# A change to a kernel

A Trainium2 kernel in raw Bass. Each change is traced through the code before it is run; then its result is given, and at the end why.

## The inputs

From the reference program:

~~~python
kernel_name = 'mk_prb_d2_jaxref_r8_184e05'
~~~

The reference program's inputs, by name, type and shape:

~~~text
L0_attn_h_t: float32 [8, 1024, 128]
L0_attn_W_DQ: float32 [128, 32]
L0_attn_b_DQ: float32 [32]
L0_attn_W_UQ: float32 [32, 1024]
L0_attn_b_UQ: float32 [1024]
L0_attn_W_DKV: float32 [128, 32]
L0_attn_b_DKV: float32 [32]
L0_attn_W_UK: float32 [32, 1024]
L0_attn_b_UK: float32 [1024]
L0_attn_W_UV: float32 [32, 1024]
L0_attn_b_UV: float32 [1024]
L0_attn_W_QR: float32 [32, 256]
L0_attn_b_QR: float32 [256]
L0_attn_W_KR: float32 [128, 32]
L0_attn_b_KR: float32 [32]
L0_attn_W_O: float32 [1024, 128]
L0_attn_b_O: float32 [128]
L0_ffn_router_w: float32 [8, 128]
L0_ffn_w_gate: float32 [8, 256, 128]
L0_ffn_w_up: float32 [8, 256, 128]
L0_ffn_w_down: float32 [8, 128, 256]
L1_attn_qkv_w: float32 [384, 128]
L1_attn_qkv_b: float32 [384]
L1_attn_proj_w: float32 [128, 128]
L1_attn_proj_b: float32 [128]
L1_ffn_router_weight: float32 [8, 128]
L1_ffn_router_bias: float32 [8]
L1_ffn_gate_up_proj: float32 [8, 512, 128]
L1_ffn_gate_up_proj_bias: float32 [8, 512]
L1_ffn_down_proj: float32 [8, 128, 256]
L1_ffn_down_proj_bias: float32 [8, 128]
~~~

## The kernel

This version passes the check below. Parts that the changes do not touch are left out, as marked.

~~~python
from contextlib import ExitStack
import numpy as np
import concourse.bass as bass
from concourse import mybir
F32 = mybir.dt.float32
F32R = mybir.dt.float32r
ALU = mybir.AluOpType
ACT = mybir.ActivationFunctionType
X = mybir.AxisListType.X
P = 128
BATCH = 8
SEQ = 1024
NT = SEQ // P
D = 128
BANK = 512
HALVES = SEQ // BANK
HQ = P // 2
STRIPS = slice(0, HQ), slice(HQ, P)
LN_EPS = 1e-5
H0, DK, DC, DR = 8, 128, 32, 32
KD = DC + DR
SCALE = 1.0 / float(np.sqrt(DK + DR))
QUAD = P // DC
QUADS = H0 // QUAD
# ... lines 25 to 54 left out
E, F = 8, 256
FH = F // P
# ... lines 57 to 59 left out
ALPHA, LIMIT = 1.702, 7.0
# ... lines 61 to 77 left out
DVE_STEPS_BEFORE = 2
GATE_SLOTS = 4
UNITS_EACH = FH * HALVES
CHUNKS = E * FH
CHUNK_SLOTS = 4
CHUNK = 2 * 2 * P
BLOCKS = (2 * SEQ + E * (P - 1)) // P
ROWS = BLOCKS * P
BLOCK_GROUPS = -(-BLOCKS // 4)
# ... lines 87 to 94 stand in the diff
    quad, s = divmod(w, PERIOD)
    if not 0 <= quad < QUADS or not QUERY_LEAD <= s < QUAD_STEPS:
# ... lines 97 to 103 left out
        self.sem, self.per, self.start = sem, per, start
    def at(self, b, k):
        return k if b is None else b.times(self.per) + (self.start + k)
# ... lines 107 to 111 left out
def two_layer_kernel(nc, ins, out):
    with ExitStack() as ctx:
        def sb(name, shape, dt=F32):
            return ctx.enter_context(nc.sbuf_tensor(name, shape, dt))
        def signal(name, per=0, start=0):
            return Signal(ctx.enter_context(nc.semaphore(name)), per, start)
# ... lines 118 to 126 left out
        key_base = xT_first[:, 0:BANK]
        shared = sb("shared", [P, 6 * SEQ], F32R)
        early_high, late_high = (shared[:, i * QUAD * BANK:(i + 1) * QUAD * BANK].rearrange("p (h c) -> p h c", h=QUAD)
                                 for i in (0, 2))
        key_low = sb("key_low", [P, QUAD, BANK], F32R)
        query_a = sb("query_a", [P, SEQ], F32R)
        query_b = sb("query_b", [P, SEQ], F32R)
        probs = sb("probs", [P, 3, SEQ])
# ... lines 135 to 142 left out
        x_high, x_low = shared[:, 0:SEQ], shared[:, SEQ:2 * SEQ]
        beta = o_latent[0:2 * H0, 0, :, :].rearrange("p n q -> p (n q)").rearrange("p (s c) -> p s c", s=2)
        beta_rows = nc.dram_tensor("beta_rows", (2, H0, 2, BANK), F32, kind="Internal").ap()
        def key_high(h):
# ... lines 147 to 155 stand in the diff
        tmp = room[:, 5 * SEQ:6 * SEQ].rearrange("p (n c) -> p n c", n=NT)
        v_comp = room[:, 6 * SEQ:7 * SEQ].rearrange("p (n c) -> p n c", n=NT)
        xT = [xT_first[:, :], room[:, 7 * SEQ:8 * SEQ]]
        q_normT = room[:, 7 * SEQ:8 * SEQ]
        heads_out, heads_outT = tmp, room[:, 6 * SEQ:7 * SEQ]
# ... lines 161 to 179 left out
        gate_wT = probs[0:E, 1, :]
        gate_bc = shared[:, 2 * SEQ:(2 + GATE_SLOTS) * SEQ].bitcast(F32).rearrange("p (s c) -> p s c", s=GATE_SLOTS)
# ... lines 182 to 188 stand in the diff
        pair_a, pair_b = (ffn[:, i, :].rearrange("p (n e j) -> p n e j", n=NT, e=E) for i in range(2))
        cmp_room = ffn[:, 2, 0:BLOCKS * E].rearrange("p (j e) -> p j e", e=E)
        block_s, block_h, block_hT = ([ffn_flat[:, (3 * i + s) * F:(3 * i + s + 1) * F] for s in range(3)] for i in range(3))
        y_pair = ffn_flat[:, 0:2 * SEQ].rearrange("p (k n d) -> p k n d", k=2, d=D)
        xs = ffn_flat[:, 6 * BANK:6 * BANK + ROWS].rearrange("p (j d) -> p j d", d=D)
# ... lines 194 to 197 left out
        w_res = sb("w_res", [P, E, 2, 2 * F], F32R)
        w_res_flat = w_res[:, :, :, :].rearrange("p e h c -> p (e h c)")
        chosen = sb("chosen", [P, NT + 1, E])
# ... lines 201 to 206 left out
        before = sb("before", [P, P])
        pool_spare = sb("pool_spare", [P, 2])
        steps_of_p = sb("steps_of_p", [P, NT])
        block_no = sb("block_no", [P, BLOCKS])
        x_rows = nc.dram_tensor("x_rows", (ROWS, D), F32, kind="Internal").ap()
        y_rows = nc.dram_tensor("y_rows", (ROWS, D), F32, kind="Internal").ap()
        xs_parts = [shared[:, 2 * SEQ + h * 2 * BANK:2 * SEQ + (h + 1) * 2 * BANK] for h in range(2)]
        ys = probs[:, :, :].rearrange("p a b -> p (a b)")[:, 0:ROWS].rearrange("p (j d) -> p j d", d=D)
        ident = sb("ident", [P, P])
# ... lines 216 to 218 left out
        earlier = sb("earlier", [P, E, E])
        w_absorb = sb("w_absorb", [P, H0, P])
        w_beta = sb("w_beta", [P, 2 * H0])
        b_dq = sb("b_dq", [P, 1])
        w_kq = sb("w_kq", [P, HALVES, P])
        b_k = sb("b_k", [P, 1])
        w_dkv = sb("w_dkv", [P, DC])
        b_dkv = sb("b_dkv", [P, DC])
        w_o = sb("w_o", [P, QUADS, D])
        b_o = sb("b_o", [P, D])
        w_down = [sb(f"w_down{l}", [P, E * FH, D]) for l in range(2)]
        w_down_flat = w_down[0][:, :, :].rearrange("p f d -> p (f d)")
        w_router = [sb(f"w_router{l}", [P, E]) for l in range(2)]
        b_router = sb("b_router", [P, E])
        b_gate = sb("b_gate", [P, E * FH])
        room_of_gate = sb("room_of_gate", [P, E * FH])
        silu_bias = sb("silu_bias", [P, 1])
        b_up = sb("b_up", [P, E * FH])
        b_down = sb("b_down", [E, D])
        w_qkv = sb("w_qkv", [P, 3 * D])
        b_qkv = sb("b_qkv", [P, 3 * D])
        w_proj = sb("w_proj", [P, D])
        b_proj = sb("b_proj", [P, D])
# ... lines 242 to 247 left out
        uq_T = prep(P, H0, DC + 1)
        uk_T = prep(P, H0, DC)
        uv_T = prep(P, H0, DC)
        wo_heads = prep(P, H0, D)
        b_uv = prep(P, H0)
        dq_T = prep(DC, D)
        q_rope = prep(DC + 1, H0, DR)
        b_o_in = prep(P, D)
        ps = ctx.enter_context(nc.psum_tensor("ps", [P, 8, BANK], F32))
# ... lines 257 to 259 left out
            return ps[:, turn_bank(t, c), :].rearrange("p (k q) -> p k q", k=NT)
        def half_of(t, c):
# ... lines 262 to 268 stand in the diff
        prep_act = signal("prep_act")
        x_loaded = signal("x_loaded", 16, start=16)
        x_taken = signal("x_taken", 1)
        y_stored = signal("y_stored", 16, start=1)
        dve_step = signal("dve_step", DVE_STEPS, start=DVE_STEPS_BEFORE)
        var_ready = signal("var_ready", 3, start=1)
        rstd_ready = signal("rstd_ready", 3, start=1)
# ... lines 276 to 282 left out
        beta_high = signal("beta_high", 1, start=1)
        beta_ready = signal("beta_ready", 1, start=1)
# ... lines 285 to 287 left out
        query_low = signal("query_low", 2, start=2)
# ... lines 289 to 292 left out
        low_zeroed = signal("low_zeroed")
# ... lines 294 to 311 left out
        res_high = signal("res_high")
        rows_zeroed = signal("rows_zeroed")
# ... lines 314 to 333 left out
        raw_in = [signal(f"raw_in{l}") for l in range(2)]
        prep_high = signal("prep_high")
        prep_low = signal("prep_low")
        parts_stored = [signal(f"parts_stored{i}") for i in range(len(W_PIECES))]
# ... lines 338 to 348 left out
        limits_ready = signal("limits_ready")
# ... lines 350 to 376 left out
        heads_ready = signal("heads_ready", 2)
        headsT_mm = signal("headsT_mm", 2)
# ... lines 379 to 420 stand in the diff
                             ).then_inc(w_loaded[f % CHUNK_SLOTS].sem, 16)
            def spread_queries(b):
                sp.wait_ge(query_low.sem, query_low.at(b, 2))
                for c, made in enumerate((slice(HQ, P), slice(0, HQ))):
# ... lines 425 to 427 left out
                    for strip in STRIPS:
                        sp.dma_start(query_b[strip.start:strip.start + DC, tokens].bitcast(F32),
                                     query_a[made.start:made.start + DC, tokens].bitcast(F32)).then_inc(query_in.sem, 16)
            def store_beta(b):
                sp.wait_ge(beta_ready.sem, beta_ready.at(b, 1))
                sp.dma_start(beta_rows.rearrange("s h t c -> (s h) t c"), beta).then_inc(beta_stored.sem, 16)
            def load_beta(quad):
                for c in range(2):
# ... lines 436 to 448 stand in the diff
                sp.wait_ge(x_taken.sem, x_taken.at(b, 1))
                sp.dma_start(x_in[:, :, :], ins["x"][bass.ds((index + 1) % BATCH, 1), :, :].rearrange("a (n p) d -> p (a n) d", p=P)
# ... lines 451 to 453 left out
                sp.dma_start(xs, x_rows[:, :].rearrange("(j p) d -> p j d", p=P)).then_inc(xs_loaded.sem, 16)
                sp.wait_ge(exp_done.sem, exp_done.at(b, NT * QUAD))
                load_beta(1)
                for q in range(BLOCK_GROUPS):
                    part = group_blocks(q)
                    sp.wait_ge(ys_ready.sem, ys_ready.at(b, q + 1))
                    sp.dma_start(y_rows[part[0] * P:(part[-1] + 1) * P, :].rearrange("(j p) d -> p j d", p=P),
                                 ys[:, part[0]:part[-1] + 1, :]).then_inc(ys_stored.sem, 16)
# ... lines 462 to 471 left out
                for f in range(CHUNK_SLOTS, CHUNKS + CHUNK_SLOTS):
# ... lines 473 to 481 left out
                    sp.wait_ge(gu_ready.sem, gu_ready.at(b, (f - CHUNK_SLOTS + 1) * HALVES))
# ... lines 483 to 488 left out
        def _(pool):
            nc.gpsimd.memset(minus_half[:, :], -0.5).then_inc(pool_consts.sem, 1)
            nc.gpsimd.memset(ident[:, :], 0.0).then_inc(pool_consts.sem, 1)
# ... lines 492 to 506 left out
                                    ).then_inc(pool_consts.sem, 1)
            nc.gpsimd.memset(before[:, :], 1.0).then_inc(pool_consts.sem, 1)
# ... lines 509 to 520 stand in the diff
                pool.wait_ge(y_stored.sem, y_stored.at(b, 0))
                pool.wait_ge(x_loaded.sem, x_loaded.at(b, 0))
                nc.gpsimd.tensor_tensor(x_mid[:, :, :], x_in[:, :, :],
                                        b_o[:, :].unsqueeze(1).to_broadcast([P, NT, D]), ALU.add
# ... lines 525 to 543 left out
                for u in range(UNITS):
# ... lines 545 to 554 left out
                    if u == FLOW_WEIGHTS[4]:
                        pool.wait_ge(inv_flow_ready.sem, inv_flow_ready.at(b, 1))
                        nc.gpsimd.tensor_tensor(heads(weighted[:, :, D:2 * D]), heads(flow_k),
                                                per_head(inv_flow[:, 1, :]), ALU.mult).then_inc(weighted_k.sem, 1)
# ... lines 559 to 563 left out
                    if u == FLOW_VALUES:
                        pool.wait_ge(flow_act.sem, flow_act.at(b, 2))
                        nc.gpsimd.tensor_tensor(heads(v_comp), heads(flow_v), per_head(source_exp), ALU.mult
                                                ).then_inc(v_ready.sem, 1)
        @block.scalar
# ... lines 569 to 579 stand in the diff
                    nc.scalar.copy(xT[l][:, c * BANK:(c + 1) * BANK], ps[:, bank + c, :]).then_inc(xT_ready.sem, 1)
            def router_exp(b, k):
# ... lines 582 to 584 left out
            def copy_gatesT(b):
                act.wait_ge(gateT_mm.sem, gateT_mm.at(b, 1))
                nc.scalar.copy(gate_wT, banks(4)[0:E, :]).then_inc(gateT_ready.sem, 1)
            def experts_out(b):
                for c in range(HALVES):
                    act.wait_ge(down_done.sem, down_done.at(b, UNITS))
                    nc.scalar.copy(y_T[:, c * BANK:(c + 1) * BANK], ps[:, 4 + c, :]).then_inc(yT_ready.sem, 1)
            def key_base_first(b):
                act.wait_ge(k_proj.sem, k_proj.at(b, 1))
# ... lines 594 to 602 stand in the diff
                                         bias=b_dq[rows, :]).then_inc(query_high.sem, 1)
            def head_round(b, h, bank, k):
# ... lines 605 to 617 stand in the diff
                b = Sequence(index)
                def split_high():
                    act.wait_ge(xT_ready.sem, xT_ready.at(b, 4))
                    nc.scalar.copy(x_high, xT[1]).then_inc(x_high_ready.sem, 1)
                def attention_step(w):
                    t = tile_of(w - T_LAG)
                    if t is not None:
# ... lines 625 to 627 left out
                        nc.scalar.copy(half_of(t, 0), half_turned(t, 0)).then_inc(low_copied.sem, 1)
                    g = group_at(w, SCALES_LAG)
                    if g is not None:
# ... lines 631 to 633 left out
                        nc.scalar.copy(scale_sb[:, g % 2, :], ps[:, 7, P:2 * P]).then_inc(scale_ready.sem, 1)
# ... lines 635 to 652 left out
                def tokens_high(q):
                    n = len(group_blocks(q)) * P
                    act.wait_ge(xsT_mm.sem, xsT_mm.at(b, q + 1))
                    nc.scalar.copy(xs_parts[0][:, q % 2 * BANK:q % 2 * BANK + n], ps[:, 2, 0:n]).then_inc(xs_high_ready.sem, 1)
                tokens_high(0)
                for j in range(BLOCKS + BLOCK_DOWN_LAG):
# ... lines 659 to 668 left out
                    if 0 <= i < BLOCKS:
# ... lines 670 to 672 left out
                        nc.scalar.copy(block_hT[i % 3], ps[:, 3 + i % 2, 0:F]).then_inc(hT_copied.sem, 1)
# ... lines 674 to 684 left out
                for u in range(UNITS):
                    act.wait_ge(gu_ready.sem, gu_ready.at(b, u + 1))
                    nc.scalar.activation(ffn_g[:, u % 3, :], ps[:, u % 2, :], ACT.Relu, scale=-1.0,
                                         bias=room_of_gate[:, u // HALVES:u // HALVES + 1]).then_inc(gate_lim.sem, 1)
# ... lines 689 to 700 left out
                    if u in (FLOW_SUMS2, FLOW_SUMS2 + 1):
                        c = u - FLOW_SUMS2
                        act.wait_ge(qnT_mm.sem, qnT_mm.at(b, c + 1))
                        nc.scalar.copy(q_normT[:, c * BANK:(c + 1) * BANK], ps[:, 6, :]).then_inc(qnT_ready.sem, 1)
# ... lines 705 to 709 left out
                    if u == FLOW_HEADS - 1:
                        for c in range(2):
                            act.wait_ge(headsT_mm.sem, headsT_mm.at(b, c + 1))
                            nc.scalar.copy(heads_outT[:, c * BANK:(c + 1) * BANK], ps[:, 6 + c, :]
                                           ).then_inc(headsT_ready.sem, 1)
                    if u == NEXT_KEYS:
# ... lines 716 to 722 stand in the diff
                experts_out(b)
                if index + 1 < BATCH:
                    for h in range(2, QUAD):
# ... lines 726 to 770 stand in the diff
                ins.then_inc(dve_step.sem, 1)
                dve.wait_ge(dve_step.sem, dve_step.at(b, count[0]))
# ... lines 773 to 784 left out
            def norm_apply(l, x, tiles):
                for n in tiles:
                    nc.vector.tensor_scalar(x_norm[l][:, n, :], x[:, n, :], mean_var[:, n, 0:1], rstd[:, n:n + 1],
                                            ALU.subtract, ALU.mult).then_inc(norm_ready.sem, 1)
            def key_base_second():
                dve.wait_ge(k_proj.sem, k_proj.at(b, 1))
# ... lines 791 to 799 stand in the diff
                rows, tokens = slice(KD * (1 - c) + DC, KD * (2 - c)), slice(c * BANK, (c + 1) * BANK)
                nc.vector.scalar_tensor_tensor(query_a[rows, tokens], ps[rows, 6 + c, :], b_dq[rows, :],
                                               query_a[rows, tokens].bitcast(F32), ALU.add, ALU.subtract
                                               ).then_inc(query_low.sem, 1)
            def head_rest(h, bank, k):
                dve.wait_ge(head_high.sem, head_high.at(b, k))
                for c in range(2):
                    rows = slice(2 * DC * c, 2 * DC * c + DC)
                    nc.vector.tensor_tensor(key_low[rows, h % QUAD, :], ps[rows, bank, :], key_high(h)[rows, :].bitcast(F32),
                                            ALU.subtract).then_inc(head_low.sem, 1)
            def take_latents(b, bank):
                dve.wait_ge(logits_mm.sem, logits_mm.at(b, 1))
                nc.vector.tensor_copy(logits_first[:, :, :].rearrange("p n e -> p (n e)"),
                                      ps[:, bank, NT * DC:NT * (DC + E)]).then_inc(logits_taken.sem, 1)
                dve.wait_ge(latent_mm.sem, latent_mm.at(b, 1))
                nc.vector.tensor_tensor(latent[:, :, :], ps[:, bank, 0:NT * DC].rearrange("p (n c) -> p n c", c=DC),
                                        b_dkv[:, :].unsqueeze(1).to_broadcast([P, NT, DC]), ALU.add
                                        ).then_inc(latent_ready.sem, 1)
            nc.vector.memset(spare[:, 1:2], 0.0).then_inc(y_added.sem, 1)
            dve.wait_ge(x_loaded.sem, 16)
            link(norm_stats(x_in, range(NT)), aggregates_next=True)
# ... lines 821 to 838 stand in the diff
                    return v.unsqueeze(2).to_broadcast([P, NT, E])
                def ranks(logits):
                    by_j = logits[:, :, :].unsqueeze(2).to_broadcast([P, NT, E, E])
                    by_e = logits[:, :, :].unsqueeze(3).to_broadcast([P, NT, E, E])
# ... lines 843 to 949 left out
                def experts_add(b):
                    for c in range(2):
                        dve.wait_ge(y_mm.sem, y_mm.at(b, c + 1))
                        nc.vector.tensor_tensor(
                            x_mid[:, 4 * c:4 * c + 4, :], x_mid[:, 4 * c:4 * c + 4, :],
                            ps[:, 6 + c, :].rearrange("p (n d) -> p n d", d=D), ALU.add).then_inc(y_added.sem, 1)
# ... lines 956 to 960 left out
                def attention_step(w):
                    g = group_at(w, SCALED_LAG)
                    if g is not None:
# ... lines 964 to 966 left out
                        nc.vector.tensor_tensor(o_latent[:, g // NT, g % NT, :], ps[:, 7, 0:P],
                                                scale_sb[:, g % 2, :], ALU.mult).then_inc(u_scaled.sem, 1)
# ... lines 969 to 990 left out
                    if COMBINE_STEP <= w < COMBINE_STEP + 2 * NT:
# ... lines 992 to 998 left out
                        nc.vector.scalar_tensor_tensor(x_mid[:, n, :], y_pair[:, choice, n, :],
                                                       (r_s1, r_s2)[choice][:, n:n + 1], x_mid[:, n, :],
                                                       ALU.mult, ALU.add).then_inc(combined.sem, 1)
# ... lines 1002 to 1037 left out
                def outputs(q):
                    part = group_blocks(q)
                    dve.wait_ge(ys_mm.sem, ys_mm.at(b, q + 1))
                    nc.vector.tensor_copy(ys[:, part[0]:part[-1] + 1, :].rearrange("p j d -> p (j d)"),
                                          ps[:, 5 + q % 2, 0:len(part) * D]).then_inc(ys_ready.sem, 1)
                assert next(route, "end") == "end" and next(place, "end") == "end"
                for j in range(BLOCKS + BLOCK_DOWN_LAG + 1):
# ... lines 1045 to 1048 left out
                    if j < BLOCKS:
# ... lines 1050 to 1052 left out
                        nc.vector.tensor_tensor(block_h[j % 3].rearrange("p (a c) -> p a c", a=FH),
                                                block_s[j % 3].rearrange("p (a c) -> p a c", a=FH),
                                                ps[:, j % 2, :].rearrange("p (a k c) -> p a k c", a=FH, k=2)[:, :, 1, :],
                                                ALU.mult).then_inc(block_done.sem, 1)
# ... lines 1057 to 1082 left out
                def limits(u):
# ... lines 1084 to 1087 left out
                    nc.vector.tensor_scalar(ffn_u[u % 3], ps[:, 2 + u % 2, :], b_up[:, f:f + 1], 1.0 + LIMIT,
                                            ALU.add, ALU.min).then_inc(up_lim.sem, 1)
# ... lines 1090 to 1093 left out
                def product(u):
# ... lines 1095 to 1098 left out
                    nc.vector.scalar_tensor_tensor(ffn_gu[:, u % 3, :], ffn_u[u % 3], 1.0 - LIMIT,
                                                   ffn_s[:, u % 3, :], ALU.max, ALU.mult).then_inc(gu_done.sem, 1)
# ... lines 1101 to 1119 left out
                def flow_step(u):
# ... lines 1121 to 1137 left out
                    if u == FLOW_WEIGHTS[5]:
                        nc.vector.tensor_tensor(heads(weighted[:, :, 0:D]), heads(flow_q), per_head(inv_flow[:, 0, :]),
                                                ALU.mult).then_inc(weighted_q.sem, 1)
# ... lines 1141 to 1186 left out
                for u in range(UNITS):
                    if u >= 2 and u + 1 < UNITS:
                        limits(u + 1)
                    if u >= 1:
                        product(u)
                    flow_step(u)
# ... lines 1193 to 1199 stand in the diff
                    for h in range(QUAD):
                        head_rest(h, RUN_BANKS[h], QUAD + h + 1)
                dve.wait_ge(proj_added.sem, proj_added.at(b, 2))
                if index == BATCH - 1:
                    experts_add(b)
# ... lines 1205 to 1228 stand in the diff
                    mm = nc.tensor.transpose(ps[:, bank + n // 4, (n % 4) * P:(n % 4 + 1) * P], x_norm[l][:, n, :],
                                             ident[:, :])
                    if n % 4 == 3:
                        mm.then_inc(normT_ready.sem, 1)
            def key_projection(b):
                pe.wait_ge(xT_ready.sem, xT_ready.at(b, 2))
                for c in range(HALVES):
# ... lines 1236 to 1246 stand in the diff
                                 ).then_inc(head_mm.sem, 1)
            def latents(b, bank, tiles):
# ... lines 1249 to 1267 left out
            def experts(b, beside, next_heads):
                def gate_up(u):
# ... lines 1270 to 1276 left out
                    if c == 0:
                        slot = f % CHUNK_SLOTS
                        pe.wait_ge(w_loaded[slot].sem, w_loaded[slot].at(b, 16 * (f // CHUNK_SLOTS + 1)))
# ... lines 1280 to 1335 left out
            def chosen_experts(b, beside):
# ... lines 1337 to 1380 left out
                for j in range(BLOCKS + BLOCK_DOWN_LAG):
# ... lines 1382 to 1387 left out
                    if 0 <= j - TRANSPOSE_LAG < BLOCKS:
                        turn(j - TRANSPOSE_LAG)
                    if j >= BLOCK_DOWN_LAG:
                        down(j - BLOCK_DOWN_LAG)
# ... lines 1392 to 1402 stand in the diff
                    j, n = t % QUAD, (t // QUAD) % NT
                    h = t // (NT * QUAD) * QUAD + j
# ... lines 1405 to 1410 left out
                    if t == NT * QUAD:
                        pe.wait_ge(block_done.sem, block_done.at(b, BLOCKS))
                    if t == 1:
                        pe.wait_ge(head_low.sem, head_low.at(b, 0))
                    if t == NT * QUAD + 1:
                        pe.wait_ge(hT_copied.sem, hT_copied.at(b, BLOCKS))
# ... lines 1417 to 1421 left out
                def transpose_probs(t):
# ... lines 1423 to 1432 left out
                    for k in range(NT):
                        for c, done in enumerate((pT_low, pT_high)):
                            rows = STRIPS[c]
# ... lines 1436 to 1515 left out
                def flow_step(u):
# ... lines 1517 to 1537 left out
                    if u == FLOW_KV:
                        pe.wait_ge(beta_ready.sem, beta_ready.at(b, 1))
# ... lines 1540 to 1568 left out
                    if u == NEXT_KEYS:
                        pe.wait_ge(qnT_ready.sem, qnT_ready.at(b, 2))
# ... lines 1571 to 1577 stand in the diff
                    if k == 0:
                        pe.wait_ge(proj_added.sem, proj_added.at(b, 2))
# ... lines 1580 to 1584 left out
def kernel(**inputs):
# ... lines 1586 to 1636 left out
    ins = {k[3:]: nc.dram_tensor(k, v.shape, mybir.dt.from_np(v.dtype), kind="ExternalInput").ap()
# ... lines 1638 to 1643 left out
~~~

## The check

Each version is built for the chip and then run in the instruction-level simulator with its race detector on. The run must end, and the outputs must be finite and agree with the reference within bounds. A version can fail by a data race, a semaphore race, a deadlock, NaN or inf, wrong values, a read of memory that it has not written, or a refusal by the build. The simulator fills memory that was never written with NaN and refuses most reads of bytes that still belong to an earlier tile.

## Change 1, to the kernel above

~~~diff
--- before.py
+++ after.py
@@ -87,8 +87,7 @@
 TRANSPOSE_LAG = 2
 BLOCK_DOWN_LAG = 4
 GATHERS = 4
-PREP_FIRST = 2 + NT + BLOCKS
-PREP_ALL = PREP_FIRST + 5 + 6 + 5
+PREP_ALL = 2 + 1 + 1 + NT + BLOCKS + 3
 def group_blocks(q):
     return range(4 * q, min(4 * q + 4, BLOCKS))
 def tile_of(w):
@@ -147,9 +146,7 @@
             return early_high[:, h, :] if h < QUAD else late_high[:, h - QUAD, :]
         w_split = sb("w_split", [P, CHUNK_SLOTS, 2, 2 * P], F32R)
         w_parts = nc.dram_tensor("w_parts", (CHUNKS, P, CHUNK), F32, kind="Internal").ap()
-        w_prep = [v.rearrange("p (f h c) -> p f h c", h=2, c=2 * P)
-                  for v in (shared[:, 0:4 * SEQ], shared[:, 4 * SEQ:6 * SEQ], key_low[:, :, :].rearrange("p h c -> p (h c)"))]
-        W_PIECES = (slice(0, 8), slice(8, 12), slice(12, 16))
+        W_PIECES = (slice(0, CHUNKS // 2), slice(CHUNKS // 2, CHUNKS))
         room = probsT[:, :, :].rearrange("p a b -> p (a b)")
         qkv = room[:, 0:NT * 3 * D].rearrange("p (n c) -> p n c", n=NT)
         weighted = room[:, 3 * SEQ:5 * SEQ].rearrange("p (n c) -> p n c", n=NT)
@@ -182,7 +179,8 @@
         gate_rows = nc.dram_tensor("gate_rows", (E, SEQ), F32, kind="Internal").ap()
         ffn = sb("ffn", [P, 12, BANK])
         ffn_flat = ffn[:, :, :].rearrange("p a b -> p (a b)")
-        w_raw = [v.rearrange("p (f c) -> p f c", c=2 * P) for v in (room[:, 4 * SEQ:8 * SEQ], ffn_flat[:, 0:4 * SEQ])]
+        w_raw = [v.rearrange("p (f c) -> p f c", c=2 * P) for v in (room[:, 4 * SEQ:8 * SEQ], ffn_flat[:, 2 * SEQ:6 * SEQ])]
+        w_high = shared[:, 2 * SEQ:6 * SEQ].rearrange("p (f c) -> p f c", c=2 * P)
         ffn_s, ffn_g, ffn_gu = ffn[:, 0:3, :], ffn[:, 3:6, :], ffn[:, 6:9, :]
         ffn_u = [ffn[:, 9, :], ffn[:, 10, :], o_rest[:, 0:BANK]]
         ffn_h4 = ffn[:, 11, :]
@@ -262,7 +260,11 @@
             return probsT[:, t % (2 * QUAD), :].rearrange("p (k q) -> p k q", k=NT)[:, :, c * HQ:(c + 1) * HQ]
         def banks(a, n=2):
             return ps[:, a:a + n, :].rearrange("p a b -> p (a b)")
+        first_in = signal("first_in")
         weights_in = signal("weights_in")
+        absorb_ready = signal("absorb_ready")
+        kq_ready = signal("kq_ready")
+        query_zeroed = signal("query_zeroed")
         pool_consts = signal("pool_consts")
         prep_mm = signal("prep_mm")
         prep_sb = signal("prep_sb")
@@ -379,42 +381,39 @@
         headsT_ready = signal("headsT_ready", 2)
         proj_mm = signal("proj_mm", 2)
         proj_added = signal("proj_added", 2)
+        first_loads = [
+            (uq_T, "UQ_T"), (uk_T, "UK_T"), (q_rope, "Q_rope"), (dq_T, "DQ_T"), (b_k[:, :], "b_K"),
+            (w_dkv[:, :], "W_DKV"), (w_router[0][:, :], "router0"),
+        ]
         loads = [
-            (uq_T, "UQ_T"), (uk_T, "UK_T"), (uv_T, "UV_T"), (wo_heads, "W_O"), (b_uv, "b_UV"), (dq_T, "DQ_T"),
-            (q_rope, "Q_rope"), (b_k[:, :], "b_K"), (w_dkv[:, :], "W_DKV"),
-            (w_down[0][:, :, :], "down0"),
-            (w_router[0][:, :], "router0"), (w_qkv[:, :], "W_QKV"), (w_proj[:, :], "W_PROJ"),
-            (w_down[1][:, :, :], "down1"),
+            (uv_T, "UV_T"), (wo_heads, "W_O"), (b_uv, "b_UV"), (w_down[0][:, :, :], "down0"),
+            (w_qkv[:, :], "W_QKV"), (w_proj[:, :], "W_PROJ"), (w_down[1][:, :, :], "down1"),
             (w_router[1][:, :], "router1"), (b_gate[:, :], "b_gate"), (b_up[:, :], "b_up"), (b_down[:, :], "b_down"),
         ]
-        rows = [(b_dkv, "b_DKV", DC), (b_o_in, "b_O", D), (b_qkv, "b_QKV", 3 * D), (b_proj, "b_PROJ", D),
-                (b_router, "b_ROUTER", E)]
-        ALL_WEIGHTS = 16 * (len(loads) + len(rows) + QUAD + HALVES)
+        rows = [(b_o_in, "b_O", D), (b_qkv, "b_QKV", 3 * D), (b_proj, "b_PROJ", D), (b_router, "b_ROUTER", E)]
+        FIRST_WEIGHTS = 16 * (len(first_loads) + 1 + QUAD + HALVES)
+        ALL_WEIGHTS = 16 * (len(loads) + len(rows))
         block = ctx.enter_context(nc.Block())
         @block.sync
         def _(sp):
             sp.dma_start(x_in[:, :, :], ins["x"][0, :, :].rearrange("(n p) d -> p n d", p=P)
                          ).then_inc(x_loaded.sem, 16)
+            for dst, name in first_loads:
+                sp.dma_start(dst, ins[name]).then_inc(first_in.sem, 16)
+            for c in range(HALVES):
+                sp.dma_start(w_kq[:, c, KD * c:KD * (c + 1)], ins["W_K"][:, 0:KD]).then_inc(first_in.sem, 16)
+            for j in range(QUAD):
+                sp.dma_start(b_dq[DC * j:DC * (j + 1), :], ins["b_DQ1"][0:DC, :]).then_inc(first_in.sem, 16)
+            sp.dma_start(b_dkv[:, :], ins["b_DKV"].partition_broadcast(P)).then_inc(first_in.sem, 16)
             for l in (1, 0):
                 sp.dma_start(w_raw[l], ins[f"gate_up{l}"].rearrange("p f a b -> p f (a b)")).then_inc(raw_in[l].sem, 16)
-            for c in range(HALVES):
-                sp.dma_start(w_kq[:, c, KD * c:KD * (c + 1)], ins["W_K"][:, 0:KD]).then_inc(weights_in.sem, 16)
-            for j in range(QUAD):
-                sp.dma_start(b_dq[DC * j:DC * (j + 1), :], ins["b_DQ1"][0:DC, :]).then_inc(weights_in.sem, 16)
+            sp.wait_ge(rows_zeroed.sem, 1)
+            sp.dma_start(x_rows[:, :].rearrange("(j p) d -> p j d", p=P), ys).then_inc(rows_zeroed.sem, 16)
             for dst, name in loads:
                 sp.dma_start(dst, ins[name]).then_inc(weights_in.sem, 16)
             for dst, name, n in rows:
                 sp.dma_start(dst[:, 0:n], ins[name].partition_broadcast(P)).then_inc(weights_in.sem, 16)
             sp.sem_inc(y_stored.sem, 1)
-            sp.wait_ge(rows_zeroed.sem, 1)
-            sp.dma_start(x_rows[:, :].rearrange("(j p) d -> p j d", p=P), ys).then_inc(rows_zeroed.sem, 16)
-            for i, piece in enumerate(W_PIECES):
-                sp.wait_ge(prep_low.sem, i + 1)
-                sp.dma_start(w_parts[piece, :, :].rearrange("f p c -> p f c"),
-                             w_prep[i].rearrange("p f h c -> p f (h c)").bitcast(F32)
-                             ).then_inc(parts_stored[i].sem, 16)
-            for stored in parts_stored:
-                sp.wait_ge(stored.sem, 16)
             def load_chunk(f):
                 f %= CHUNKS
                 sp.dma_start(w_split[:, f % CHUNK_SLOTS, :, :].rearrange("p h c -> p (h c)").bitcast(F32), w_parts[f, :, :]
@@ -436,13 +435,20 @@
                     sp.dma_start(key_low[2 * DC * c + DC:2 * DC * c + DC + 2, :, :].bitcast(F32),
                                  beta_rows[c, quad * QUAD:(quad + 1) * QUAD, :, :].rearrange("h t c -> t h c")
                                  ).then_inc(beta_in.sem, 16)
-            for f in range(CHUNK_SLOTS):
-                load_chunk(f)
+            store_beta(None)
             spread_queries(None)
-            store_beta(None)
             sp.wait_ge(low_zeroed.sem, 1)
             sp.wait_ge(beta_stored.sem, beta_stored.at(None, 16))
             load_beta(0)
+            for i, piece in enumerate(W_PIECES):
+                sp.wait_ge(prep_low.sem, i + 1)
+                for h, part in enumerate((w_high[:, piece, :].bitcast(F32), w_raw[1][:, piece, :])):
+                    sp.dma_start(w_parts[piece, :, h * 2 * P:(h + 1) * 2 * P].rearrange("f p c -> p f c"),
+                                 part).then_inc(parts_stored[i].sem, 16)
+            for stored in parts_stored:
+                sp.wait_ge(stored.sem, 32)
+            for f in range(CHUNK_SLOTS):
+                load_chunk(f)
             for index in range(BATCH):
                 b = Sequence(index)
                 sp.wait_ge(norm_ready.sem, norm_ready.at(b, 0))
@@ -509,12 +515,19 @@
             pool.wait_ge(pool_consts.sem, 10)
             nc.gpsimd.affine_select(out=before[:, :], in_=before[:, :], compare_op=ALU.is_ge, fill=0.0, base=-1,
                                     pattern=[[1, P]], channel_multiplier=-1).then_inc(pool_consts.sem, 1)
-            nc.gpsimd.memset(probs[:, :, :], 0.0).then_inc(rows_zeroed.sem, 1)
+            nc.gpsimd.memset(query_b[:, :].bitcast(F32), 0.0).then_inc(query_zeroed.sem, 1)
+            pool.wait_ge(query_zeroed.sem, 1)
+            for c in range(2):
+                nc.gpsimd.memset(query_b[2 * DC * c + DC:2 * DC * c + DC + 2, :].bitcast(F32), 1.0
+                                 ).then_inc(query_zeroed.sem, 1)
+                pool.wait_ge(query_zeroed.sem, 2 + c)
             def inverse_deviation(b, k, tiles=slice(0, NT)):
                 pool.wait_ge(var_ready.sem, var_ready.at(b, k))
                 nc.gpsimd.tensor_tensor(rstd[:, tiles], var_eps[:, tiles], minus_half[:, tiles], ALU.pow
                                         ).then_inc(rstd_ready.sem, 1)
             inverse_deviation(None, 1)
+            nc.gpsimd.memset(probs[:, :, :], 0.0).then_inc(rows_zeroed.sem, 1)
+            nc.gpsimd.memset(key_low[:, :, :].bitcast(F32), 0.0).then_inc(low_zeroed.sem, 1)
             pool.wait_ge(prep_sb.sem, PREP_ALL)
             for index in range(BATCH):
                 b = Sequence(index)
@@ -569,11 +582,7 @@
         def _(act):
             act.wait_ge(raw_in[1].sem, 16)
             for i, piece in enumerate(W_PIECES):
-                nc.scalar.copy(w_prep[i][:, :, 0, :], w_raw[1][:, piece, :]).then_inc(prep_high.sem, 1)
-            act.wait_ge(raw_in[0].sem, 16)
-            nc.scalar.copy(w_res[:, :, 0, :], w_raw[0].rearrange("p (e a) c -> p e (a c)", e=E)).then_inc(res_high.sem, 1)
-            act.wait_ge(weights_in.sem, ALL_WEIGHTS)
-            nc.scalar.mul(w_down[1][:, :, :], w_down[1][:, :, :], 1.0 / ALPHA).then_inc(prep_act.sem, 1)
+                nc.scalar.copy(w_high[:, piece, :], w_raw[1][:, piece, :]).then_inc(prep_high.sem, 1)
             def copy_xT(b, l, before, bank):
                 for c in range(2):
                     act.wait_ge(normT_ready.sem, normT_ready.at(b, before + c + 1))
@@ -594,9 +603,9 @@
                 rows = STRIPS[0]
                 nc.scalar.activation(key_base[rows, :], ps[rows, 6, :], ACT.Identity, bias=b_k[rows, :]
                                      ).then_inc(base_first.sem, 1)
-            def beta_round(b):
+            def beta_round(b, bank):
                 act.wait_ge(beta_mm.sem, beta_mm.at(b, 1))
-                nc.scalar.copy(beta[:, 0, :].bitcast(F32R), ps[0:2 * H0, 6, :]).then_inc(beta_high.sem, 1)
+                nc.scalar.copy(beta[:, 0, :].bitcast(F32R), ps[0:2 * H0, bank, :]).then_inc(beta_high.sem, 1)
             def queries_round(b):
                 for c, rows in enumerate((STRIPS[1], STRIPS[0])):
                     nc.scalar.activation(query_a[rows, c * BANK:(c + 1) * BANK], ps[rows, 6 + c, :], ACT.Identity,
@@ -605,13 +614,15 @@
                 act.wait_ge(head_mm.sem, head_mm.at(b, k))
                 nc.scalar.copy(key_high(h), ps[:, bank, :]).then_inc(head_high.sem, 1)
             copy_xT(None, 0, 0, 6)
+            act.wait_ge(raw_in[0].sem, 16)
+            nc.scalar.copy(w_res[:, :, 0, :], w_raw[0].rearrange("p (e a) c -> p e (a c)", e=E)).then_inc(res_high.sem, 1)
             key_base_first(None)
+            beta_round(None, 4)
             queries_round(None)
-            beta_round(None)
-            for stored in parts_stored:
-                act.wait_ge(stored.sem, 16)
             for h in range(QUAD):
                 head_round(None, h, RUN_BANKS[h], h + 1)
+            act.wait_ge(weights_in.sem, ALL_WEIGHTS)
+            nc.scalar.mul(w_down[1][:, :, :], w_down[1][:, :, :], 1.0 / ALPHA).then_inc(prep_act.sem, 1)
             act.wait_ge(rows_zeroed.sem, 17)
             act.wait_ge(limits_ready.sem, 2)
             for index in range(BATCH):
@@ -716,7 +727,7 @@
                         key_base_first(b)
                         queries_round(b)
                     if u == NEXT_BETA:
-                        beta_round(b)
+                        beta_round(b, 6)
                 if index + 1 < BATCH:
                     for h in range(2):
                         head_round(b, h, RUN_BANKS[h], QUAD + h + 1)
@@ -726,45 +737,8 @@
                         head_round(b, h, RUN_BANKS[h], QUAD + h + 1)
         @block.vector
         def _(dve):
-            for i, piece in enumerate(W_PIECES):
-                dve.wait_ge(prep_high.sem, i + 1)
-                nc.vector.tensor_tensor(w_prep[i][:, :, 1, :], w_raw[1][:, piece, :],
-                                        w_prep[i][:, :, 0, :].bitcast(F32), ALU.subtract).then_inc(prep_low.sem, 1)
-            dve.wait_ge(res_high.sem, 1)
-            nc.vector.tensor_tensor(w_res[:, :, 1, :], w_raw[0].rearrange("p (e a) c -> p e (a c)", e=E),
-                                    w_res[:, :, 0, :].bitcast(F32), ALU.subtract).then_inc(prep_sb.sem, 1)
-            nc.vector.memset(chosen[:, NT, :], 0.0).then_inc(prep_sb.sem, 1)
-            for i in range(NT):
-                nc.vector.memset(steps_of_p[:, i:i + 1], float(P * i)).then_inc(prep_sb.sem, 1)
-            for j in range(BLOCKS):
-                nc.vector.memset(block_no[:, j:j + 1], float(j)).then_inc(prep_sb.sem, 1)
-            nc.vector.memset(silu_bias[:, :], ALPHA * LIMIT).then_inc(limits_ready.sem, 1)
-            dve.wait_ge(weights_in.sem, ALL_WEIGHTS)
-            nc.vector.tensor_scalar(room_of_gate[:, :], b_gate[:, :], -1.0, LIMIT, ALU.mult, ALU.add
-                                    ).then_inc(limits_ready.sem, 1)
             nc.vector.memset(w_absorb[:, :, :], 0.0).then_inc(prep_sb.sem, 1)
             nc.vector.memset(w_beta[:, :], 0.0).then_inc(prep_sb.sem, 1)
-            nc.vector.memset(query_b[:, :].bitcast(F32), 0.0).then_inc(prep_sb.sem, 1)
-            dve.wait_ge(prep_sb.sem, PREP_FIRST + 3)
-            for c in range(2):
-                nc.vector.memset(query_b[2 * DC * c + DC:2 * DC * c + DC + 2, :].bitcast(F32), 1.0).then_inc(prep_sb.sem, 1)
-            dve.wait_ge(prep_mm.sem, 1)
-            for c, rows in enumerate(STRIPS):
-                product = ps[rows, 0, 0:H0 * (DC + 1)].rearrange("p (h i) -> p h i", h=H0)
-                for copy in range(2):
-                    at = KD * c + DC * copy
-                    nc.vector.tensor_scalar(w_absorb[rows, :, at:at + DC], product[:, :, 0:DC], SCALE, None, ALU.mult
-                                            ).then_inc(prep_sb.sem, 1)
-                nc.vector.tensor_scalar(w_beta[rows, H0 * c:H0 * (c + 1)], product[:, :, DC], SCALE, None, ALU.mult
-                                        ).then_inc(prep_sb.sem, 1)
-            for c in range(HALVES):
-                nc.vector.tensor_copy(w_kq[:, c, KD * (1 - c):KD * (2 - c)].rearrange("p (a b) -> p a b", a=2),
-                                      ps[:, 1, 0:DC].unsqueeze(1).to_broadcast([P, 2, DC])).then_inc(prep_sb.sem, 1)
-            nc.vector.tensor_copy(w_o[:, :, :].rearrange("p a b -> p (a b)"), ps[:, 4, 0:QUADS * D]
-                                  ).then_inc(prep_sb.sem, 1)
-            nc.vector.tensor_tensor(b_o[:, :], ps[:, 5, 0:D], b_o_in, ALU.add).then_inc(prep_sb.sem, 1)
-            nc.vector.tensor_scalar(b_up[:, :], b_up[:, :], 1.0, None, ALU.add).then_inc(prep_sb.sem, 1)
-            dve.wait_ge(prep_sb.sem, PREP_ALL)
             b, count = None, [0]
             def link(ins, aggregates_next=False):
                 count[0] += 1
@@ -791,9 +765,9 @@
                 rows = STRIPS[1]
                 nc.vector.tensor_scalar(key_base[rows, :], ps[rows, 7, :], b_k[rows, :], None, ALU.add
                                         ).then_inc(base_second.sem, 1)
-            def beta_rest():
+            def beta_rest(bank):
                 dve.wait_ge(beta_high.sem, beta_high.at(b, 1))
-                nc.vector.tensor_tensor(beta[:, 1, :].bitcast(F32R), ps[0:2 * H0, 6, :], beta[:, 0, :], ALU.subtract
+                nc.vector.tensor_tensor(beta[:, 1, :].bitcast(F32R), ps[0:2 * H0, bank, :], beta[:, 0, :], ALU.subtract
                                         ).then_inc(beta_ready.sem, 1)
             def queries_rest(c):
                 dve.wait_ge(query_high.sem, query_high.at(b, c + 1))
@@ -821,18 +795,51 @@
             norm_variance()
             dve.wait_ge(rstd_ready.sem, 1)
             norm_apply(0, x_in, range(NT))
-            take_latents(None, 5)
+            dve.wait_ge(prep_mm.sem, 1)
+            for c in range(HALVES):
+                nc.vector.tensor_copy(w_kq[:, c, KD * (1 - c):KD * (2 - c)].rearrange("p (a b) -> p a b", a=2),
+                                      ps[:, 1, 0:DC].unsqueeze(1).to_broadcast([P, 2, DC])).then_inc(kq_ready.sem, 1)
+            for i, piece in enumerate(W_PIECES):
+                dve.wait_ge(prep_high.sem, i + 1)
+                nc.vector.tensor_tensor(w_raw[1][:, piece, :].bitcast(F32R), w_raw[1][:, piece, :],
+                                        w_high[:, piece, :].bitcast(F32), ALU.subtract).then_inc(prep_low.sem, 1)
+            dve.wait_ge(prep_sb.sem, 2)
+            dve.wait_ge(prep_mm.sem, 2)
+            for c, rows in enumerate(STRIPS):
+                made = ps[rows, 0, 0:H0 * (DC + 1)].rearrange("p (h i) -> p h i", h=H0)
+                nc.vector.tensor_scalar(w_beta[rows, H0 * c:H0 * (c + 1)], made[:, :, DC], SCALE, None, ALU.mult
+                                        ).then_inc(absorb_ready.sem, 1)
+                for copy in range(2):
+                    at = KD * c + DC * copy
+                    nc.vector.tensor_scalar(w_absorb[rows, :, at:at + DC], made[:, :, 0:DC], SCALE, None, ALU.mult
+                                            ).then_inc(absorb_ready.sem, 1)
             key_base_second()
+            beta_rest(4)
             for c in range(2):
                 queries_rest(c)
-            beta_rest()
-            assert count[0] == DVE_STEPS_BEFORE, count[0]
-            for stored in parts_stored:
-                dve.wait_ge(stored.sem, 16)
-            nc.vector.memset(key_low[:, :, :].bitcast(F32), 0.0).then_inc(low_zeroed.sem, 1)
             dve.wait_ge(low_zeroed.sem, 1)
             for h in range(QUAD):
                 head_rest(h, RUN_BANKS[h], h + 1)
+            take_latents(None, 5)
+            assert count[0] == DVE_STEPS_BEFORE, count[0]
+            dve.wait_ge(res_high.sem, 1)
+            nc.vector.tensor_tensor(w_res[:, :, 1, :], w_raw[0].rearrange("p (e a) c -> p e (a c)", e=E),
+                                    w_res[:, :, 0, :].bitcast(F32), ALU.subtract).then_inc(prep_sb.sem, 1)
+            nc.vector.memset(chosen[:, NT, :], 0.0).then_inc(prep_sb.sem, 1)
+            for i in range(NT):
+                nc.vector.memset(steps_of_p[:, i:i + 1], float(P * i)).then_inc(prep_sb.sem, 1)
+            for j in range(BLOCKS):
+                nc.vector.memset(block_no[:, j:j + 1], float(j)).then_inc(prep_sb.sem, 1)
+            nc.vector.memset(silu_bias[:, :], ALPHA * LIMIT).then_inc(limits_ready.sem, 1)
+            dve.wait_ge(weights_in.sem, ALL_WEIGHTS)
+            nc.vector.tensor_scalar(room_of_gate[:, :], b_gate[:, :], -1.0, LIMIT, ALU.mult, ALU.add
+                                    ).then_inc(limits_ready.sem, 1)
+            nc.vector.tensor_scalar(b_up[:, :], b_up[:, :], 1.0, None, ALU.add).then_inc(prep_sb.sem, 1)
+            dve.wait_ge(prep_mm.sem, 3)
+            nc.vector.tensor_copy(w_o[:, :, :].rearrange("p a b -> p (a b)"), ps[:, 0, 0:QUADS * D]
+                                  ).then_inc(prep_sb.sem, 1)
+            nc.vector.tensor_tensor(b_o[:, :], ps[:, 1, 0:D], b_o_in, ALU.add).then_inc(prep_sb.sem, 1)
+            dve.wait_ge(prep_sb.sem, PREP_ALL)
             for index in range(BATCH):
                 b, count[0] = Sequence(index), 0
                 def wide(v):
@@ -1193,7 +1200,7 @@
                     if u == NEXT_KEYS:
                         key_base_second()
                     if u == NEXT_BETA:
-                        beta_rest()
+                        beta_rest(6)
                     if u in (NEXT_KEYS, NEXT_KEYS + 1):
                         queries_rest(u - NEXT_KEYS)
                 if index + 1 < BATCH:
@@ -1205,24 +1212,16 @@
                 assert count[0] == DVE_STEPS, count[0]
         @block.tensor
         def _(pe):
-            pe.wait_ge(weights_in.sem, ALL_WEIGHTS)
+            pe.wait_ge(first_in.sem, FIRST_WEIGHTS)
             pe.wait_ge(pool_consts.sem, 11)
+            nc.tensor.transpose(ps[:, 1, 0:DC], dq_T, ident[0:DC, 0:DC]).then_inc(prep_mm.sem, 1)
             for h in range(H0):
                 at = slice(h * (DC + 1), (h + 1) * (DC + 1))
                 for c in range(2):
                     nc.tensor.matmul(ps[KD * c:KD * c + DC, 0, at], uk_T[:, h, :], uq_T[:, h, :], start=True, stop=True)
-                    nc.tensor.matmul(ps[KD * c + DC:KD * (c + 1), 0, at], q_rope[:, h, :], ident[0:DC + 1, 0:DC + 1],
-                                     start=True, stop=True)
-            nc.tensor.transpose(ps[:, 1, 0:DC], dq_T, ident[0:DC, 0:DC])
-            for h in range(H0):
-                nc.tensor.matmul(ps[DC * (h % QUAD):DC * (h % QUAD + 1), 4, (h // QUAD) * D:(h // QUAD + 1) * D],
-                                 uv_T[:, h, :], wo_heads[:, h, :], start=True, stop=True)
-            for h in range(H0):
-                mm = nc.tensor.matmul(ps[:, 5, 0:D], b_uv[:, h:h + 1].to_broadcast([P, P]), wo_heads[:, h, :],
-                                      start=(h == 0), stop=(h == H0 - 1))
+                    mm = nc.tensor.matmul(ps[KD * c + DC:KD * (c + 1), 0, at], q_rope[:, h, :],
+                                          ident[0:DC + 1, 0:DC + 1], start=True, stop=True)
             mm.then_inc(prep_mm.sem, 1)
-            pe.wait_ge(prep_sb.sem, PREP_ALL)
-            pe.wait_ge(prep_act.sem, 1)
             def transpose_norm(b, l, bank):
                 for n in range(NT):
                     pe.wait_ge(norm_ready.sem, norm_ready.at(b, l * NT + n + 1))
@@ -1236,11 +1235,12 @@
                     mm = nc.tensor.matmul(ps[:, 6 + c, :], w_kq[:, c, :], xT[0][:, c * BANK:(c + 1) * BANK],
                                           start=True, stop=True)
                 mm.then_inc(k_proj.sem, 1)
-            def beta_products(b):
+            def beta_products(b, bank):
                 pe.wait_ge(base_first.sem, base_first.at(b, 1))
                 pe.wait_ge(base_second.sem, base_second.at(b, 1))
-                pe.wait_ge(query_low.sem, query_low.at(b, 2))
-                nc.tensor.matmul(ps[0:2 * H0, 6, :], w_beta[:, :], key_base, start=True, stop=True
+                if bank == 6:
+                    pe.wait_ge(query_low.sem, query_low.at(b, 2))
+                nc.tensor.matmul(ps[0:2 * H0, bank, :], w_beta[:, :], key_base, start=True, stop=True
                                  ).then_inc(beta_mm.sem, 1)
             def head_keys(h, bank):
                 nc.tensor.matmul(ps[:, bank, :], w_absorb[:, h, :], key_base, start=True, stop=True
@@ -1392,11 +1392,23 @@
             transpose_norm(None, 0, 6)
             latents(None, 5, range(NT))
             router(None, 0, 5, NT * DC)
+            pe.wait_ge(kq_ready.sem, HALVES)
             key_projection(None)
-            beta_products(None)
-            pe.wait_ge(beta_ready.sem, beta_ready.at(None, 1))
+            pe.wait_ge(absorb_ready.sem, 6)
+            beta_products(None, 4)
+            pe.wait_ge(query_low.sem, query_low.at(None, 2))
             for h in range(QUAD):
                 head_keys(h, RUN_BANKS[h])
+            pe.wait_ge(weights_in.sem, ALL_WEIGHTS)
+            for h in range(H0):
+                nc.tensor.matmul(ps[DC * (h % QUAD):DC * (h % QUAD + 1), 0, (h // QUAD) * D:(h // QUAD + 1) * D],
+                                 uv_T[:, h, :], wo_heads[:, h, :], start=True, stop=True)
+            for h in range(H0):
+                mm = nc.tensor.matmul(ps[:, 1, 0:D], b_uv[:, h:h + 1].to_broadcast([P, P]), wo_heads[:, h, :],
+                                      start=(h == 0), stop=(h == H0 - 1))
+            mm.then_inc(prep_mm.sem, 1)
+            pe.wait_ge(prep_sb.sem, PREP_ALL)
+            pe.wait_ge(prep_act.sem, 1)
             for index in range(BATCH):
                 b = Sequence(index)
                 def scores(t):
@@ -1571,7 +1583,7 @@
                         pe.wait_ge(sums2_taken.sem, sums2_taken.at(b, 1))
                         key_projection(b)
                     if u == NEXT_BETA:
-                        beta_products(b)
+                        beta_products(b, 6)
                 def next_heads(k):
                     if index + 1 == BATCH:
                         return
~~~

### Trace

**1. The hunks, in order.**
- `PREP_ALL` recounted; `PREP_FIRST` removed.
- `w_prep` removed; `W_PIECES` becomes two pieces of 8 chunks.
- `w_raw[1]` moves to `ffn_flat[:, 2*SEQ:6*SEQ]`; new `w_high` at `shared[:, 2*SEQ:6*SEQ]`.
- New semaphores `first_in`, `absorb_ready`, `kq_ready`, `query_zeroed`.
- Loads split into `first_in` and `weights_in`; the `x_rows` zeroing moves ahead of `loads`.
- SP: `store_beta` first; `w_parts` stores (two DMAs per piece) and `load_chunk` move behind `load_beta(0)`.
- Pool: takes the `query_b` and `key_low` memsets; the `probs` memset moves later.
- ACT: writes `w_high`; `beta_round` takes a bank (4 in the prologue); the `w_res` copy and `w_down[1]` scaling move; the `parts_stored` waits go.
- DVE: preparation moves behind the norm; the low part is written in place in `w_raw[1]`; `w_o` and `b_o` are read from banks 0 and 1.
- PE: `prep_mm` counts three stages; the `w_o` and `b_o` matmuls move behind `head_keys`, into banks 0 and 1.

**2. Counts.**
- BLOCKS = (2048 + 8·127)//128 = 23, so `PREP_ALL` = 2+1+1+8+23+3 = 38. DVE increments of `prep_sb`: 2 memsets, `w_res` 1, `chosen` 1, 8, 23, then `b_up`, `w_o`, `b_o` 3, total 38.
- `FIRST_WEIGHTS` = 16·(7+1+4+2) = 224, against 7+2+4+1 = 14 DMAs.
- `ALL_WEIGHTS` = 16·(11+4) = 240, against 15 DMAs.
- `absorb_ready`: 2 strips × 3 = 6. `kq_ready`: 2. `parts_stored[i]`: 32, the full count of both DMAs.
- `dve.wait_ge(prep_sb.sem, 2)` comes while only the two memsets have been issued.
- `prep_mm` takes 1 from the transpose, 2 from the last bank-0 matmul, 3 from the last `b_o` matmul, all attached to PE instructions. Every count agrees.

**3. Does `query_zeroed` order the `query_b` memsets before the SP writes?** No printed engine other than Pool waits on it. SP's `spread_queries(None)` waits `query_low` ≥ 2. That comes from DVE `queries_rest`, which follows `dve.wait_ge(rstd_ready.sem, 1)`. Pool increments `rstd_ready` in `inverse_deviation(None, 1)`, issued after `pool.wait_ge(query_zeroed.sem, 3)` on trip c = 1. The chain holds, and Pool's own waits at 1, 2, 3 separate the overlapping memsets.

**4. `w_high` against its aliases in `shared`.** `early_high` is columns 0:2048 and `w_high` is 2048:6144. The prologue's `head_round` for h = 0..3 writes `early_high` only, which is why the ACT `parts_stored` waits can go. `late_high` (4096:6144), `xs_parts` (2048:4096) and `gate_bc` overlap `w_high`, and their first writers sit in the batch loop. In trip 0, ACT's `tokens_high(0)` writes 2048:2560 after `xsT_mm`, which transposes `xs`. SP issues the `xs` load after `sp.wait_ge(stored.sem, 32)` for both pieces, so that write is behind the stores, provided PE waits on `xs_loaded` (left out). The `late_high` writer for h = 4..7 in trip 0 is left out. `x_high` at 0:1024 does not overlap.

**5. `w_raw[1]` against its aliases in `ffn`.** It now spans 2048:6144. `pair_a`, `pair_b` (0:1024) and `cmp_room` (1024:1208) lie below it, so routing does not touch it. `block_s` is 0:768, `block_h` 768:1536, `block_hT` 1536, 1792 and 2048:2304. The third `block_hT` slot overlaps piece 0, but ACT writes it in the block loop after `tokens_high(0)`, hence behind the chain of step 4. `xs` (3072:6016) is SP's own load after the waits at 32. `y_pair` ends at 2048.

**6. The in-place subtraction.** DVE waits `prep_high` ≥ i+1, which means ACT has finished reading that piece and that `raw_in[1]` reached 16. Input and output cover identical bytes in a `tensor_tensor`, which has no two-port mode. Piece 0 is columns 0:2048 of the view and piece 1 is 2048:4096, disjoint. The store DMAs use float32 on both sides (`w_high...bitcast(F32)`, `w_raw[1]` as float32), so SP casts nothing. The destination columns `h*256:(h+1)*256` keep the high-then-low layout that `load_chunk` reads.

**7. `w_raw[0]` in `room[4096:8192]` is now read late: is it overwritten first?** `xT[0]` is `xT_first`, so the prologue `copy_xT` stays clear. `probsT`, `xT[1]` and `tmp` are written in the loop. ACT's loop writes follow PE work, and PE enters its loop after `pe.wait_ge(prep_sb.sem, PREP_ALL)`, which includes the `w_res` subtraction. Pool has the same wait. The prep tensors' location (lines 242 to 247) is left out. The diff header names `w_down_flat` on `w_down[0]`, but `w_down[0]` is itself loaded by `loads`, so nothing printed ties `prep` to it.

**8. Banks 0 and 1, first use.** DVE reads bank 1 after `prep_mm` ≥ 1 while PE writes bank 0, a different bank. DVE reads bank 0 after `prep_mm` ≥ 2. PE's later writes to both banks follow `pe.wait_ge(kq_ready.sem, HALVES)` and `pe.wait_ge(absorb_ready.sem, 6)`.

**9. Banks 0 and 1, second use: do the `w_o` matmuls collide with the head readers?** After `head_keys` PE waits only on `weights_in`, then writes banks 0 and 1. Nothing printed orders this after `head_round` or `head_rest`, so it is safe only if `RUN_BANKS` excludes 0 and 1. `RUN_BANKS` is left out. What the printed lines show: in the loop, `next_heads` runs beside the experts, whose gate and up use banks 0 to 3 and whose outputs use 4 and 5. The change also drops `pe.wait_ge(beta_ready...)` before `head_keys` and keeps only `query_low` ≥ 2, and moves `take_latents(None, 5)` behind `head_rest`.

**10. Banks 4 and 5 under `head_keys`.** DVE runs `beta_rest(4)` before `queries_rest`, and ACT runs `beta_round(None, 4)` before `queries_round`. `query_low` ≥ 2 therefore comes from instructions behind the bank-4 readers on in-order queues, which covers bank 4 along with 6 and 7. Bank 5 is read by `take_latents` after all four `head_rest` calls, so a head in bank 5 would overwrite the latents, and a head in 0 or 1 would meet step 9. Four distinct banks avoiding 0, 1 and 5 exist among 2, 3, 4, 6, 7. The move of `w_o` from bank 4 to 0 and `b_o` from 5 to 1 is consistent with that, but the deciding line is not printed.

**11. Banks 6 and 7.** ACT's `queries_round` reads `ps[STRIPS[1], 6]` and `ps[STRIPS[0], 7]`; DVE's `key_base_second` reads `ps[STRIPS[1], 7]`, a different bank and quadrant pair. `queries_rest(c)` waits `query_high` ≥ c+1.

**12. Deadlock?** SP blocks on `rows_zeroed` ≥ 1 before `loads`. Pool reaches that memset after `var_ready`, which needs only `x_loaded`. SP then issues `loads` before `store_beta`, so `weights_in` does not depend on any later SP wait. `prep_low` comes early on DVE. `b_k`, `b_dq`, `b_dkv` reach ACT and DVE through PE's `first_in` wait and `k_proj` or `latent_mm`. `load_beta(0)` waits `low_zeroed`, as does `head_rest`; their partitions (32:34, 96:98 against 0:32, 64:96) are disjoint. No cycle appears.

**13. Forecast.** No printed line shows a fault. The riskiest new access is the SP read of `w_high` and `w_raw[1]` under their loop aliases, closed by `sp.wait_ge(stored.sem, 32)` ahead of the `xs` load. What stays open rests on unprinted lines (`RUN_BANKS`, the `late_high` writer). The version is expected to pass.

Verdict before the run: it passes the check (chance of passing: 62 in 100).

### Result

The version passed the check. It also gave the right result on a Trainium2 chip.

## Why change 1 passed

A near version failed with a data race:

~~~text
RaceCondition: Serialization hazard (Pool instruction with Q7 core 0 writing SBUF partitions 32-47 then Pool instruction with Q7 core 2 writing SBUF partitions 32-47): the earlier instruction is Pool instruction #18 and engine Pool is only synchronized with Pool instructions through #17 when the current instruction issues; two Q7 cores both reading, or both writing, the same 16 SBUF partitions at the same time can corrupt data and hang the Pool engine (seen on trn2 hardware). Make the Pool engine wait for the earlier instruction's completion before it issues the current one.
Earlier instruction:
[cut]
~~~

From that version to this one:

~~~diff
--- before.py
+++ after.py
@@ -521,4 +521,5 @@
                 nc.gpsimd.memset(query_b[2 * DC * c + DC:2 * DC * c + DC + 2, :].bitcast(F32), 1.0
                                  ).then_inc(query_zeroed.sem, 1)
+                pool.wait_ge(query_zeroed.sem, 2 + c)
             def inverse_deviation(b, k, tiles=slice(0, NT)):
                 pool.wait_ge(var_ready.sem, var_ready.at(b, k))
~~~

The change moves the `query_b` memsets from VectorE to Pool, and that is where it could most easily have broken. The two memsets of 1.0 cover partitions 32:34 (c = 0) and 96:98 (c = 1). The rule comes from the message: two Q7 cores both writing the same 16 SBUF partitions at once can corrupt data and hang Pool, so the later instruction must wait for the earlier one's completion. The Trainium skill, "GPSIMD Engine Reference", agrees that consecutive Pool instructions are no barrier between the cores.

Cores count from the operand's start partition, so the c = 0 memset is core 0 writing in 32-47, as the message's earlier instruction #18 does. The later one has core 2 writing 32-47, so its output starts at partition 0. The c = 1 memset writes in 96-111, so it is not the later one; the next Pool instruction in the code, and the first after it to start at partition 0, is the `tensor_tensor` into `rstd` in `inverse_deviation(None, 1)`, whose only wait is on `var_ready`. The bytes differ; the shared partitions make the hazard.

The near version lacks `pool.wait_ge(query_zeroed.sem, 2 + c)`. With it, Pool waits for 2 after the first memset and 3 after the second, so both are complete before `rstd` is written. In the kernel before the change these memsets ran on VectorE, where no Q7 core takes part.

The trace in hindsight. Step 3 named the deciding line, the waits at 1, 2, 3 on `query_zeroed`, but credited it only with separating "overlapping memsets" and ordering SP's writes. The Q7 hazard against the `rstd` write went unexamined, as did the unwaited Pool neighbours `rstd`, `probs` and `key_low`. The counts 38, 224 and 240 recompute. Step 7 is false in "The diff header names `w_down_flat`": that name stands in the kernel listing, in no diff header. Steps 4, 7, 9 and 10 rested on left-out lines (the `xs_loaded` wait, the `late_high` writer, the prep location, `RUN_BANKS`). The pass settles those doubts: no race was reported, and the chip result was right.

To carry over. When instructions move to Pool, check each against the Pool instructions after it, counting Q7 cores from each operand's start partition. Where different cores would write the same 16 partitions, even in different tensors, look for a wait on the earlier instruction's completion.
